# A change to a kernel

A Trainium2 kernel in raw Bass. Each change is traced through the code before it is run; then its result is given, and at the end why.

## The inputs

From the reference program:

~~~python
kernel_name = 'mk_decoder_postln_d1_seqx_r2_21c912'
~~~

The reference program's inputs, by name, type and shape:

~~~text
x: float32 [4, 2048, 512]
ctx_1024: float32 [4, 154, 512]
mask_Bx1x1xS2_ik0: int32 [4, 1, 1, 154]
L0_attn_W_qk: float32 [512, 512]
L0_attn_W_v: float32 [512, 512]
L0_attn_alibi_slope: float32 [1]
L0_xattn_Wv: float32 [512, 512]
L0_xattn_Wk: float32 [512, 512]
L0_xattn_Wq: float32 [512, 512]
L0_xattn_Wo: float32 [512, 512]
L0_ffn_Wv: float32 [512, 512]
L0_ffn_bv: float32 [512]
L0_ffn_Wg: float32 [8, 512]
L0_ffn_bg: float32 [8]
L0_ffn_Wp: float32 [8, 8, 512]
L0_ffn_alpha: float32 []
L0_ffn_g_r: float32 [8]
L0_ffn_b_r: float32 [8]
L0_ffn_g_c: float32 [8]
L0_ffn_b_c: float32 [8]
L0_ffn_W1: float32 [8, 32, 512]
L0_ffn_b1: float32 [8, 32]
L0_ffn_W2: float32 [8, 512, 32]
L0_ffn_b2: float32 [8, 512]
~~~

## The kernel

This version passes the check below. Parts that the changes do not touch are left out, as marked.

~~~python
from contextlib import ExitStack
import concourse.bass as bass
from concourse import mybir
P = 128
B, S, D = 4, 2048, 512
C = D // P
NT = S // P
CTX = 154
CREM = CTX - P
Q = 32
HEADS, DH = 16, 32
E, INNER, PV = 8, 32, 8
EPS = 1e-5
GW = E + E * PV + E * INNER
# ... lines 15 to 17 left out
FROM_ONE = 1
# ... lines 19 to 25 left out
def product(pe, out, left, right, start, stop, skip=False):
    (lh, ll), (rh, rl) = left, right
    pe.matmul(out, ll, rh, start=start, stop=False, skip_group_check=skip)
    pe.matmul(out, lh, rl, start=False, stop=False, skip_group_check=skip)
    return pe.matmul(out, lh, rh, start=False, stop=stop, skip_group_check=skip)
class Chain:
    def __init__(self, engine, sem, per_pass, before=0):
        self.engine, self.sem, self.per_pass, self.n, self.before = engine, sem, per_pass, 0, before
# ... lines 34 to 37 left out
class Weight:
    def __init__(self, nc, scope, name, dram):
        rows, n = dram.shape
        self.chunks, self.dram = rows // P, dram
        self.taken = self.chunks + (name == "w2")
        shape = [P, self.chunks, n]
        self.high = scope.enter_context(nc.sbuf_tensor(f"post_{name}_hi", shape, F32R))
        with ExitStack() as first:
            self.whole = first.enter_context(nc.sbuf_tensor(f"post_{name}", shape, F32))
        self.low = scope.enter_context(nc.sbuf_tensor(f"post_{name}_lo", shape, F32R))
        self.pair = self.high, self.low
# ... lines 49 to 53 left out
    def take_high(self, act, c):
        act.wait_ge(self.loaded, 16)
        act.activation(self.high[:, c, :], self.whole[:, c, :], ACT.Copy).then_inc(self.high_taken, 1)
    def take_low(self, dve, c):
        dve.wait_ge(self.high_taken, c + 1)
        dve.tensor_tensor(self.low[:, c, :], self.whole[:, c, :], self.high[:, c, :].bitcast(F32),
                          ALU.subtract).then_inc(self.low_taken, 1)
    def low_rows_into_high(self, dve, c, rows):
        dve.wait_ge(self.low_taken, self.chunks)
        dve.tensor_copy(self.high[rows, c, :], self.low[rows, c, :].bitcast(F32)).then_inc(self.low_taken, 1)
    def wait_split(self, pe):
        pe.wait_ge(self.low_taken, self.taken)
class TurnedRows:
    def __init__(self, nc, scope, dram):
        self.dram = dram
        self.tiles = [scope.enter_context(nc.sbuf_tensor(f"post_x1T_{part}", [P, 16, C, Q], F32R)) for part in ("hi", "lo")]
        self.landed = scope.enter_context(nc.semaphore("p_x1T_in"))
        self.rows_stored = [scope.enter_context(nc.semaphore(f"a_stored{i}")) for i in range(2)]
        self.stored = [scope.enter_context(nc.semaphore(f"a_x1T_stored{i}")) for i in range(2)]
    def load(self, sp, g):
        for part in range(2):
            tiles = self.dram[part][bass.ds(g, 1)].rearrange("g j t (a k) n -> j k (g t a) n", a=4)
            for j in range(4):
                sp.dma_start(self.tiles[part][Q * j:Q * j + Q].bitcast(F32).rearrange("k m c n -> k m (c n)"), tiles[j]) \
                  .then_inc(self.landed, 16)
def attention_part(nc, xT, ident, ready, turned, ctx, fold, x_rows, xT_tiles, wqk_d, wvT_d, slope_d, x1_d):
    NCH = [(i + 4) // 4 for i in range(NT)]
    CUM = [sum(NCH[:i]) for i in range(NT + 1)]
    ROWS = CUM[NT]
    def scored(i, k):
        last, single = NCH[i] - 1, i % 4 == 0 and i > 0
        start = 512 * k - (P if single and k == last else 0)
        end = min(512 * (k + 1) - (P if single and k == last - 1 else 0), (i + 1) * P)
        return start, end - start
    def step(name, *at, ahead=False):
        return (name, ahead, *at)
    def weighted(i, between):
        n = NCH[i]
        steps = [step("pT", i, 0)] + between[0]
        for k in range(n):
            steps += [step("pT", i, k + 1)] * (k + 1 < n) + [step("pv", i, k)]
            steps += [step("out", i)] * (k == n - 1)
            steps += between[1] if k == 0 else between[2] if k == n - 2 else []
        return steps + between[3]
    LEAD = 3
    PAIRS = (NT - 2) // 2
    def loop_steps(more):
        def turn(i):
            return [step("xt", i)] * (i >= 0)
        def high(i):
# ... lines 104 to 127 stand in the diff
        between[2] = [*high(NT - 2), *between[2], *low(NT - 2)]
# ... lines 129 to 137 stand in the diff
        before = sum(KINDS[other] * len(uses[ring][other]) for other in list(KINDS)[:list(KINDS).index(kind)])
        count = len(uses[ring][kind])
        n = before + uses[ring][kind].index(key)
        if KINDS[kind] == 1:
            return n // per
        assert count % 2 == 0
        return i * (count // per) + n // per
    def bank_of(ring, kind, key):
        return position(ring, kind, 0, key) % 2
    with ExitStack() as scope:
        def sb(name, shape, dt=F32):
            return scope.enter_context(nc.sbuf_tensor("attn_" + name, shape, dt))
        def sem(name):
            return scope.enter_context(nc.semaphore(name))
        def split(name, shape):
            return sb(name + "_hi", shape, F32R), sb(name + "_lo", shape, F32R)
        NB = B * CTX
        with ExitStack() as early:
            def early_sb(name, shape, dt=F32):
                return early.enter_context(nc.sbuf_tensor("ctx_" + name, shape, dt))
            ctx_sb = early_sb("ctx", [P, C, NB])
            ctx_wk = early_sb("wk", [P, C, D])
            ctx_wv = early_sb("wv", [P, C, D])
            ctx_kT = early_sb("kT_all", [P, B, C, CTX])
            ctx_vm = early_sb("vm_all", [P, B, D])
            ctx_vr = early_sb("vr_all", [P, B, C, P])
            mask_in = early_sb("mask_in", [1, B, CTX], I32)
            mask_row = early_sb("mask_row", [1, B, CTX])
            folded = early_sb("folded", [P, C, GW])
            fold_bv = early_sb("fold_bv", [P, C])
            fold_bg = early_sb("fold_bg", [1, GW])
        v = split("v", [P, NT, D])
        wqk = split("wqk", [P, C, D])
        wv = split("wv", [P, C, D])
# ... lines 172 to 182 stand in the diff
        row_sum = sb("row_sum", [P, 2])
        inv_sum = sb("inv_sum", [P, 1])
        stats = sb("stats", [P, 6])
        moments = sb("moments", [P, 2])
        spread = sb("spread", [P, 1])
        rstd = sb("rstd", [P, 1])
        minus_half = sb("minus_half", [P, 1])
        eps = sb("eps", [P, 1])
        unused = sb("unused", [P, 4])
        scores = [scope.enter_context(nc.psum_tensor(f"scores{i}", [P, 512], F32)) for i in range(4)]
        trp = [scope.enter_context(nc.psum_tensor(f"a_trp{i}", [P, 512], F32)) for i in range(2)]
        mmp = [scope.enter_context(nc.psum_tensor(f"a_mmp{i}", [P, 512], F32)) for i in range(2)]
        bank = scores + trp + mmp
# ... lines 196 to 213 left out
        x_in_full = [sem(f"a_x_in_full{i}") for i in range(2)]
        xT_hi = sem("a_xT_hi")
        xT_lo = sem("a_xT_lo")
        res_full = [sem(f"a_res_full{i}") for i in range(2)]
        stored, x1T_stored, x1T_d = turned.rows_stored, turned.stored, turned.dram
        tr_full = sem("a_tr_full")
        tr_hi = sem("a_tr_hi")
# ... lines 221 to 226 stand in the diff
        s_free = sem("a_s_free")
        max_ready = sem("a_max_ready")
        exp_done = sem("a_exp_done")
        pv_done = sem("a_pv_done")
        moments_ready = sem("a_moments_ready")
        spread_ready = sem("a_spread_ready")
        rstd_ready = sem("a_rstd_ready")
# ... lines 234 to 236 left out
        x1T_ready = sem("a_x1T_ready")
# ... lines 238 to 240 left out
        def iterations(engine, body):
            body("first", 0, 0)
            with engine.Fori(0, B - 1) as i:
                body("loop", i, i)
            body("last", B - 1, 0)
        def taken(engine, ring, kind, i, key):
            k = bank_of(ring, kind, key)
            engine.wait_ge((tr_free if ring == "tr" else mm_free)[k], position(ring, kind, i, key, 2) + FROM_ONE)
            return (trp if ring == "tr" else mmp)[k]
        def out_of_bank(engine, ring, kind, i, key):
            k = bank_of(ring, kind, key)
            engine.wait_ge((tr_free if ring == "tr" else mm_free)[k], position(ring, kind, i, key, 2) + (FROM_ONE + 1))
        stage = [probs[i][:].rearrange("p (c n) -> p c n", c=C) for i in range(2)]
        @block.sync
        def _(sp):
# ... lines 256 to 268 left out
            with sp.Fori(0, B) as b:
                for j in range(NT):
                    sp.wait_ge(xT_lo, b * NT + (FROM_ONE + max(j - 1, 0)))
                    sp.dma_start(x_in[j % 2][:], xT_tiles[bass.ds(b * NT + j, 1)].rearrange("a p n -> p (a n)")) \
                      .then_inc(x_in_full[j % 2], 16)
            sp.wait_ge(s_full, B * ROWS + FROM_ONE)
            sp.wait_ge(v_full, B * NT)
            ready[0].load(sp)
            for k in range(2):
                sp.wait_ge(x1T_stored[k], 32 * (4 // 2) + 16)
            turned.load(sp, 0)
# ... lines 280 to 282 left out
        def _(pool):
            pool.memset(ctx_vr[:], 0.0).then_inc(c_preset, 1)
            pool.memset(ident[:], 0.0).then_inc(constants, 1)
            pool.wait_ge(constants, 1)
            pool.affine_select(out=ident[:], in_=ident[:], compare_op=ALU.not_equal, fill=1.0, base=0,
# ... lines 288 to 292 left out
            pool.tensor_scalar(bias[:], bias[:], slope[:, 0:1], None, ALU.mult).then_inc(constants, 1)
# ... lines 294 to 302 left out
            pool.wait_ge(c_mask_made, 1)
            pool.dma_start(ctx["mask_d"].rearrange("(a b) n -> a b n", a=1), mask_row[:]).then_inc(c_stored, 16)
            pool.wait_ge(c_k_kept, 8)
            pool.dma_start(ctx["kT_d"].rearrange("b p n -> p b n"), ctx_kT[:].rearrange("p b c n -> p b (c n)")) \
                .then_inc(c_stored, 16)
            pool.wait_ge(c_v_kept, B)
            pool.dma_start(ctx["vm_d"].rearrange("b p n -> p b n"), ctx_vm[:]).then_inc(c_stored, 16)
            pool.dma_start(ctx["vr_d"].rearrange("b p n -> p b n"), ctx_vr[:].rearrange("p b c n -> p b (c n)")) \
                .then_inc(c_stored, 16)
            for k, free in enumerate((*stored, *x1T_stored)):
                pool.dma_start(unused[:, k:k + 1], slope_d.broadcast_to([P, 1])).then_inc(free, 16)
            with pool.Fori(0, B) as b:
                for i in range(NT + 1):
                    if i < NT:
                        pool.wait_ge(stored[i % 2], 16 * (b * (NT // 2) + i // 2) + 16)
                        if i > 1:
                            pool.wait_ge(x1t_ready, b * NT + i - 1)
                        pool.sem_inc(passed, 1)
                        pool.dma_start(res[i % 2][:], x_rows[bass.ds(b * NT + i, 1)].rearrange("a p n -> p (a n)")) \
                            .then_inc(res_full[i % 2], 16)
                    if i > 0:
                        pool.wait_ge(moments_ready, b * NT + i)
                        pool.tensor_tensor(spread[:], moments[:, 1:2], eps[:], ALU.add).then_inc(spread_ready, 1)
                        pool.wait_ge(spread_ready, b * NT + i)
                        pool.tensor_tensor(rstd[:], spread[:], minus_half[:], ALU.pow).then_inc(rstd_ready, 1)
                        pool.wait_ge(x1_ready, b * NT + i)
                        pool.sem_inc(passed, 1)
                        pool.dma_start(x1_d[bass.ds(b * NT + i - 1, 1)].rearrange("a p n -> p (a n)"),
                                       res[(i - 1) % 2][:]).then_inc(stored[(i - 1) % 2], 16)
                    for j in [i - 2] * (i > 1) + [i - 1] * (i == NT):
                        pool.wait_ge(x1T_ready, b * NT + j + 1)
                        for part in range(2):
                            pool.dma_start(x1T_d[part][bass.ds(b * (NT // 4) + j // 4, 1), :, j % 4].rearrange("g j p n -> p (g j) n"),
                                           x1T_out[j % 2][part][:].bitcast(F32).rearrange("p j c n -> p j (c n)")) \
                                .then_inc(x1T_stored[j % 2], 16)
            pool.wait_ge(c_stored, 96)
        @block.tensor
        def _(pe):
            pe.wait_ge(fold_loaded, 64)
            for h in range(C):
                for d in range(C):
                    mm = pe.matmul(bank[4 + h][:, 0:GW], stage[0][:, d, h * P:(h + 1) * P], stage[1][:, d, 0:GW],
                                   start=(d == 0), stop=(d == C - 1))
                mm.then_inc(fold_full, 1)
            for d in range(C):
                mm = pe.matmul(bank[3][0:1, 0:GW], fold_bv[:, d:d + 1], stage[1][:, d, 0:GW],
                               start=(d == 0), stop=(d == C - 1))
            mm.then_inc(fold_full, 1)
            pe.wait_ge(c_loaded, 32)
            for c in range(C):
                for pair in range(2):
                    if (c, pair) == (1, 1):
                        pe.wait_ge(fold_kept, C + 1)
                    for e in range(C):
                        mm = pe.matmul(bank[2 * c + pair][:, 0:2 * CTX], ctx_wk[:, e, c * P:(c + 1) * P],
                                       ctx_sb[:, e, pair * 2 * CTX:(pair + 1) * 2 * CTX],
                                       start=(e == 0), stop=(e == C - 1))
                    mm.then_inc(c_k_full, 1)
            pe.wait_ge(c_wv_loaded, 16)
            for b in range(B):
                for part, at, n in ((0, b * CTX, P), (1, b * CTX + P, CREM)):
                    pe.wait_ge(c_k_kept, b + 4 * part + 1)
                    for e in range(C):
                        mm = pe.matmul(bank[b + 4 * part][0:n, :], ctx_sb[:, e, at:at + n], ctx_wv[:, e, :],
                                       start=(e == 0), stop=(e == C - 1))
                mm.then_inc(c_v_full, 1)
            pe.wait_ge(weight_lo, 1)
            pe.wait_ge(constants, 2)
            for free in (s_full, pv_done):
                pe.sem_inc(free, FROM_ONE)
            def body(kind, batch, n):
                for key in PLANS[kind]:
                    what, ahead, i, *part = key
# ... lines 376 to 401 stand in the diff
                        pe.wait_ge(exp_done, b * NT + i + 1)
                        out = taken(pe, "tr", kind, n, key)
                        for t in range(min(4, i + 1 - 4 * k)):
                            at = (4 * k + t) * P
                            last = pe.transpose(out[:, t * P:(t + 1) * P], probs[i % 2][:, at:at + P], ident[:])
                        last.then_inc(tr_full, 1)
                    elif what == "pv":
                        if k == 0:
                            out_pv = taken(pe, "mm", kind, n, key)
                            if i > 0:
                                out_of_bank(pe, "mm", kind, n, ("v", False, i))
                        out_of_bank(pe, "tr", kind, n, ("pT", False, i, k))
                        for t in range(min(4, i + 1 - 4 * k)):
                            last = product(pe, out_pv[:], [h[:, t * P:(t + 1) * P] for h in pT[(CUM[i] + k) % 2]],
                                           [h[:, 4 * k + t, :] for h in v], 4 * k + t == 0, 4 * k + t == i)
                        last.then_inc(pv_done, 1)
                    elif what == "v":
                        if kind == "first":
                            pe.wait_ge(weight_lo, 2)
                        pe.wait_ge(xT_lo, b * NT + (FROM_ONE + i + 1))
                        out = taken(pe, "mm", kind, n, key)
                        for c in range(C):
                            last = product(pe, out[:], [t[:, c, i * P:(i + 1) * P] for t in xT],
# ... lines 425 to 431 stand in the diff
        def _(act):
            for h in range(C):
                act.wait_ge(fold_full, h + 1)
                act.activation(folded[:, h, :], bank[4 + h][:, 0:GW], ACT.Copy).then_inc(fold_kept, 1)
            for c in range(C):
                for pair in range(2):
                    act.wait_ge(c_k_full, 2 * c + pair + 1)
                    act.activation(ctx_kT[:, 2 * pair:2 * pair + 2, c, :],
                                   bank[2 * c + pair][:, 0:2 * CTX].rearrange("p (b n) -> p b n", b=2),
                                   ACT.Copy).then_inc(c_k_kept, 1)
            for w, pair in enumerate((wqk, wv)):
                act.wait_ge(weight_in, 16 * (w + 1))
                act.activation(pair[0][:], stage[w], ACT.Copy).then_inc(weight_hi, 1)
            def body(kind, batch, n):
                for key in PLANS[kind]:
                    what, ahead, i, *part = key
                    b = batch + 1 if ahead else batch
                    if what == "xT":
                        act.wait_ge(x_in_full[i % 2], 16 * (b * (NT // 2) + i // 2 + 1))
                        act.wait_ge(s_full, b * ROWS + FROM_ONE)
                        act.activation(xT[0][:, :, i * P:(i + 1) * P], x_in[i % 2][:].rearrange("p (c n) -> p c n", c=C),
                                       ACT.Copy).then_inc(xT_hi, 1)
                    elif what == "v":
                        if kind == "first":
                            act.wait_ge(c_stored, 96)
# ... lines 457 to 469 stand in the diff
                        act.wait_ge(pv_done, b * ROWS + (FROM_ONE + max(m - 1, 0)))
                        act.wait_ge(tr_full, position("tr", kind, n, key) + 1)
                        w = min(512, (i + 1) * P - k * 512)
                        act.activation(pT[m % 2][0][:, 0:w], trp[bank_of("tr", kind, key)][:, 0:w], ACT.Copy) \
# ... lines 474 to 479 stand in the diff
                        ready[0].take_high(act, i)
                    elif what == "exps":
                        act.wait_ge(max_ready, b * NT + i + 1)
                        act.activation(probs[i % 2][:, 0:(i + 1) * P], probs[i % 2][:, 0:(i + 1) * P], ACT.Exp,
                                       bias=neg_max[:, i % 2:i % 2 + 1],
                                       accum_out=row_sum[:, i % 2:i % 2 + 1]).then_inc(exp_done, 1)
            iterations(act, body)
        @block.vector
        def _(dve):
            dve.sem_inc(xT_lo, FROM_ONE)
# ... lines 490 to 492 left out
            for w, pair in enumerate((wqk, wv)):
                dve.wait_ge(weight_hi, w + 1)
                dve.tensor_tensor(pair[1][:], stage[w], pair[0][:].bitcast(F32), ALU.subtract).then_inc(weight_lo, 1)
            dve.wait_ge(weight_lo, 2)
            dve.wait_ge(c_mask_loaded, 16)
            dve.tensor_scalar(mask_row[:], mask_in[:], 0, NEG, ALU.is_equal, ALU.mult).then_inc(c_mask_made, 1)
            dve.wait_ge(c_preset, 1)
            for b in range(B):
# ... lines 501 to 503 left out
                for r in range(4):
                    last = dve.tensor_copy(ctx_vr[32 * r:32 * r + CREM, b, :, r * DH:(r + 1) * DH], src[:, :, r, :])
                last.then_inc(c_v_kept, 1)
            dve.wait_ge(c_k_kept, 8)
            dve.wait_ge(c_v_kept, B)
            for free in (*tr_free, *mm_free, s_free):
                dve.sem_inc(free, FROM_ONE)
            def body(kind, batch, n):
                chain = Chain(dve, chain_sem, NT * 2)
                if kind != "first":
                    dve.wait_ge(constants, 7)
                for key in PLANS[kind]:
                    what, ahead, i, *part = key
                    b = batch + 1 if ahead else batch
                    r = res[i % 2]
                    if what == "xT":
                        dve.wait_ge(xT_hi, b * NT + i + 1)
                        dve.tensor_tensor(xT[1][:, :, i * P:(i + 1) * P],
                                          x_in[i % 2][:].rearrange("p (c n) -> p c n", c=C),
                                          xT[0][:, :, i * P:(i + 1) * P].bitcast(F32), ALU.subtract).then_inc(xT_lo, 1)
                    elif what == "v":
                        k = bank_of("mm", kind, key)
# ... lines 526 to 536 stand in the diff
                        w = min(512, (i + 1) * P - part[0] * 512)
                        dve.wait_ge(tr_hi, position("tr", kind, n, key) + 1)
                        dve.tensor_tensor(pT_lo[:, 0:w], trp[k][:, 0:w], pT_hi[:, 0:w].bitcast(F32),
                                          ALU.subtract).then_inc(tr_free[k], 1)
                    elif what == "scores":
                        k = part[0]
                        start, w = scored(i, k)
                        at = S - (i + 1) * P + start
                        dve.wait_ge(s_full, b * ROWS + (FROM_ONE + CUM[i] + k + 1))
                        dve.sem_inc(passed, 1)
                        dve.tensor_tensor_reduce(probs[i % 2][:, start:start + w], scores[k][:, 0:w],
                                                 bias[:, at:at + w], 1.0, CUT, ALU.add, ALU.max,
                                                 chunk_max[:, k:k + 1]).then_inc(s_free, 1)
                        if k == NCH[i] - 1:
                            dve.wait_ge(s_free, b * ROWS + (FROM_ONE + CUM[i + 1]))
                            dve.tensor_reduce(neg_max[:, i % 2:i % 2 + 1], chunk_max[:, 0:NCH[i]], X, ALU.max,
                                              negate=True).then_inc(max_ready, 1)
                    elif what == "out":
                        k = bank_of("mm", kind, ("pv", False, i, 0))
                        chain.link(dve.reciprocal(inv_sum[:], row_sum[:, i % 2:i % 2 + 1]), b)
                        dve.wait_ge(res_full[i % 2], 16 * (b * (NT // 2) + i // 2 + 1))
                        dve.wait_ge(pv_done, b * ROWS + (FROM_ONE + CUM[i + 1]))
                        dve.scalar_tensor_tensor(r[:], mmp[k][:], inv_sum[:, 0:1], r[:],
                                                 ALU.mult, ALU.add).then_inc(mm_free[k], 1)
                        out_of_bank(dve, "mm", kind, n, ("pv", False, i, 0))
# ... lines 562 to 566 left out
                    elif what == "x1":
                        dve.wait_ge(rstd_ready, b * NT + i + 1)
                        dve.tensor_scalar(r[:], r[:], moments[:, 0:1], rstd[:, 0:1],
                                          ALU.subtract, ALU.mult).then_inc(x1_ready, 1)
                    elif what == "xt":
                        dve.wait_ge(x1_ready, b * NT + i + 1)
                        dve.wait_ge(x1T_stored[i % 2], 32 * (b * (NT // 2) + i // 2) + 16)
                        blocks = x1T_out[i % 2][1][:].bitcast(F32)
                        dve.transpose(blocks.rearrange("p j c n -> p c j n"),
                                      r[:].rearrange("p (c j n) -> p c j n", c=C, j=4)).then_inc(x1t_ready, 1)
                    elif what == "xl":
                        dve.wait_ge(x1T_hi_ready, b * NT + i + 1)
                        high, low = x1T_out[i % 2]
                        dve.tensor_tensor(low[:], low[:].bitcast(F32), high[:].bitcast(F32),
                                          ALU.subtract).then_inc(x1T_ready, 1)
                assert chain.n in (0, chain.per_pass)
            iterations(dve, body)
def post_part(nc, ident, ready, turned, wg_d, w2_d, x1_d, kT_d, vm_d, vr_d, mask_d, bg_d, alpha_d, gain_d, shift_d, out_d):
# ... lines 585 to 588 left out
    TR = T * P
    KINDS = {"Q": 1, "QAW": 1, "QAM": 1, "QAMF": G - 3, "AMF": 1, "MF": 1, "F": 1}
    SCHEDULE = """
        pT.0.0 pT.0.1 xq.3 norm.1 qe.3 ranks pT.0.2 scores.2 values wo.0 gate_exp exps.2.0 wa.0 wo.1 exps.2.1 wa.1 res.0 split.0
        pT.1.0 pT.1.1 wo.2 norm.2 res.1 weigh pT.1.2 x2.0 scores.3 wa.2 wo.3 x2.1 exps.3.0 inv.0 pv.0 wa.3 exps.3.1 om.0 oT.0
        pT.2.0 pT.2.1 yv.0 norm.3 res.2 res.3 rows pT.2.2 x2.2 hT.0 scores.4 x2T.0 yw.0 ye.0 x2.3 exps.4.0 exps.4.1 split.1
        pT.3.0 pT.3.1 gate.0 norm.4 ga.0 ys.0 yv.1 pT.3.2 hT.1 scores.5 x2T.1 yw.1 ye.1 y.0 inv.1 pv.1 exps.5.0 exps.5.1 om.1 oT.1
        pT.4.0 pT.4.1 yv.2 norm.5 ys.1 hT.2 pT.4.2 scores.6 x2T.2 yw.2 ye.2 y.1 gate.1 exps.6.0 ga.1 exps.6.1
        pT.5.0 pT.5.1 yv.3 norm.6 ys.2 hT.3 pT.5.2 scores.7 x2T.3 yw.3 ye.3 y.2 inv.2 pv.2 exps.7.0 exps.7.1 om.2 oT.2 split.2
# ... lines 598 to 600 left out
    LAST = {
# ... lines 602 to 612 left out
    APART = ("MF", "F")
    FILL = """
# ... lines 615 to 629 left out
    def plan(kind):
        steps = [step for step in LAST.get(kind, FILL if kind in ("QAW", "QAM") else SCHEDULE).split()
# ... lines 632 to 636 left out
    PLANS = {kind: plan(kind) for kind in KINDS}
    uses = {ring: {kind: [s for s in plan if s[0] in names and not (s[0] == "yv" and kind in APART)]
# ... lines 639 to 643 left out
    def position(ring, kind, i, key, per=1):
        n, count = before_kind(ring, kind) + uses[ring][kind].index(key), len(uses[ring][kind])
        if KINDS[kind] == 1:
            return n // per
        assert count % per == 0
        return i * (count // per) + n // per
    def bank_of(ring, kind, key):
        return (before_kind(ring, kind) + uses[ring][kind].index(key)) % 2
# ... lines 652 to 655 left out
    with ExitStack() as scope:
        def sb(name, shape, dt=F32):
            return scope.enter_context(nc.sbuf_tensor("post_" + name, shape, dt))
        def sem(name):
            return scope.enter_context(nc.semaphore("p_" + name))
        def split(name, shape):
            return sb(name + "_hi", shape, F32R), sb(name + "_lo", shape, F32R)
# ... lines 663 to 665 left out
        x1T, x1T_in = turned.tiles, turned.landed
# ... lines 667 to 673 left out
        qT = sb("qT", [P, C, TR])
        probs = [sb(f"probs{i}", [P, HALF, CTX]) for i in range(2)]
        probs_end = [sb(f"probs_end{i}", [P, HALF, 32]) for i in range(2)]
        pT = sb("pT", [P, 5, TR])
# ... lines 678 to 692 left out
        before = sb("before", [P, E, E])
# ... lines 694 to 729 left out
        scores = scope.enter_context(nc.psum_tensor("p_scores", [P, 4, 512], F32))
        trp = [scope.enter_context(nc.psum_tensor(f"p_trp{i}", [P, 512], F32)) for i in range(2)]
        mmp = [scope.enter_context(nc.psum_tensor(f"p_mmp{i}", [P, 512], F32)) for i in range(2)]
# ... lines 733 to 740 left out
        tr_full = sem("tr_full")
        tr_hi = sem("tr_hi")
        tr_free = [sem(f"tr_free{i}") for i in range(2)]
        mm_full = sem("mm_full")
        mm_free = [sem(f"mm_free{i}") for i in range(2)]
# ... lines 746 to 784 left out
        def high_taken(engine, kind, i, *key):
            engine.wait_ge(tr_hi, position("hi", kind, i, key) + 1)
        def product_out(engine, kind, i, *key):
            k, n = bank_use("mm", kind, i, *key)
            engine.wait_ge(mm_free[k], n + 1)
# ... lines 790 to 799 left out
        def _(sp):
# ... lines 801 to 808 left out
            def load_keys(g):
                b = g // (NT // T)
                sp.dma_start(mask_row[:], mask_d[bass.ds(b, 1)].broadcast_to([P, CTX])).then_inc(keys_in, 16)
                sp.dma_start(kT[:].rearrange("p c n -> p (c n)"),
                             kT_d[bass.ds(b, 1)].rearrange("a p n -> p (a n)")).then_inc(keys_in, 16)
            def load_values(g):
                b = g // (NT // T)
                sp.dma_start(vm[:], vm_d[bass.ds(b, 1)].rearrange("a p n -> p (a n)")).then_inc(values_in, 16)
# ... lines 817 to 838 left out
            for k in range(2):
                sp.wait_ge(turned.rows_stored[k], 16 * B * NT // 2 + 16)
                sp.wait_ge(turned.stored[k], 32 * B * NT // 2 + 16)
# ... lines 842 to 848 left out
        def _(pool):
# ... lines 850 to 865 left out
            for c in range(C):
                square_part = ready[2].whole[:, c, c * P:(c + 1) * P]
                pool.tensor_tensor(square_part, square_part, ident[:], ALU.add).then_inc(identity_added, 1)
            def body(kind, q, a, m, f, i):
                for what, *at in PLANS[kind]:
                    t = at[0] if at else 0
                    if what == "norm":
# ... lines 873 to 875 left out
                        pool.tensor_tensor(probs_end[k][:, :, 0:CREM], probs[k][:, :, P:CTX],
                                           ones[:].unsqueeze(2).broadcast_to([P, HALF, CREM]),
                                           ALU.mult).then_inc(probs_ready, 1)
# ... lines 879 to 901 left out
                    elif what == "weigh":
# ... lines 903 to 905 left out
                        pool.tensor_tensor(h, h, half_w[:].unsqueeze(3).broadcast_to([P, T, E, INNER]),
                                           ALU.mult).then_inc(hid_ready, 1)
# ... lines 908 to 932 left out
        def _(pe):
            def body(kind, q, a, m, f, i):
                def tr_bank(*key):
                    k, n = bank_use("tr", kind, i, *key)
                    pe.wait_ge(tr_free[k], n)
                    return trp[k]
                def mm_bank(*key):
                    k, n = bank_use("mm", kind, i, *key)
                    pe.wait_ge(mm_free[k], n)
                    return mmp[k]
                def tr_out(*key):
                    k, n = bank_use("tr", kind, i, *key)
                    pe.wait_ge(tr_free[k], n + 1)
                def turn(src, chunks, *key):
                    out = tr_bank(*key)
                    for c in range(chunks):
                        last = pe.transpose(out[:, c * P:(c + 1) * P], src[:, c * P:(c + 1) * P], ident[:])
                    last.then_inc(tr_full, 1)
# ... lines 951 to 954 left out
                for what, *numbers in PLANS[kind]:
                    at, *part = numbers or (0,)
                    if what == "xq":
# ... lines 958 to 960 left out
                        for c in range(C):
                            last = product(pe, out[:], [h[:, c, at * P:(at + 1) * P] for h in wq],
                                           [h[:, :, c, :] for h in x1T], c == 0, c == C - 1)
                        last.then_inc(mm_full, 1)
                    elif what == "scores":
# ... lines 966 to 972 left out
                        for t2 in range(2):
                            t = 2 * pair + t2
                            for r in range(4):
                                rows = slice(32 * r, 32 * r + 32)
                                last = pe.matmul(scores[:, r, t2 * CTX:(t2 + 1) * CTX],
                                                 qT[rows, c, t * P:(t + 1) * P], kT[rows, c, :],
                                                 start=True, stop=True, skip_group_check=True)
                        last.then_inc(s_full, 1)
                    elif what == "pT":
# ... lines 982 to 987 left out
                        if k < 2:
                            for r in range(4):
                                last = pe.transpose(out[:, r * P:(r + 1) * P], probs[at % 2][:, 4 * k + r, 0:P], ident[:])
                        else:
                            ends = probs_end[at % 2][:].rearrange("p j n -> p (j n)")
                            for t2 in range(2):
                                last = pe.transpose(out[:, t2 * P:(t2 + 1) * P], ends[:, t2 * P:(t2 + 1) * P], ident[:])
                        last.then_inc(tr_full, 1)
                    elif what == "inv":
                        pe.wait_ge(inv_spread, a * NH + 2 * at + 2)
                        out = tr_bank(what, at)
                        for t in range(T):
                            heads = inv_wide[:, (2 * at + t // 2) % 4, t % 2].rearrange("p r n -> p (r n)")
                            last = pe.transpose(out[:, t * P:(t + 1) * P], heads, ident[:])
                        last.then_inc(tr_full, 1)
                    elif what == "pv":
                        if at == 0:
                            pe.wait_ge(values_in, 32 * (a + 1))
                        turned = dict(bank_use("tr", kind, i, "pT", 2 * at + 1, k) for k in range(3))
                        for k, n in turned.items():
                            pe.wait_ge(tr_free[k], n + 1)
# ... lines 1009 to 1015 left out
                    elif what == "wo":
# ... lines 1017 to 1019 left out
                        for c in range(C):
                            last = product(pe, out[:], [h[:, c, at * P:(at + 1) * P] for h in oT], [h[:, c, :] for h in wo],
                                           c == 0, c == C - 1)
                        last.then_inc(mm_full, 1)
                    elif what == "x2T":
                        pe.wait_ge(x2_ready, m * T + (FROM_ONE + at + 1))
                        turn(x2[:, at, :], C, what, at)
                    elif what == "gate":
                        tr_out("x2T", at)
                        out = mm_bank(what, at)
                        for c in range(C):
                            last = product(pe, out[:, 0:GW], [h[:, c, :] for h in x2T[at]], [h[:, c, :] for h in wg],
                                           c == 0, c == C - 1)
                        last.then_inc(mm_full, 1)
# ... lines 1034 to 1046 left out
                    elif what == "yw":
# ... lines 1048 to 1051 left out
                        last = pe.matmul(out, hT[at % 2][0][:, 2, :], w2[0][:, 2, :], start=False, stop=True)
                        if kind in APART:
                            last.then_inc(y_full, 1)
                        else:
                            last.then_inc(mm_full, 1)
            iterations(pe, body)
        @block.scalar
        def _(act):
            def body(kind, q, a, m, f, i):
                def high(out, chunks, *key):
                    k, n = use("tr", kind, i, *key)
                    act.wait_ge(tr_full, n + 1)
                    act.activation(out, trp[k][:, 0:chunks * P].rearrange("p (c n) -> p c n", c=chunks),
                                   ACT.Copy).then_inc(tr_hi, 1)
# ... lines 1066 to 1069 left out
                if kind == "QAM":
                    act.wait_ge(small_in, 64)
                    act.activation(alpha[:], alpha[:], ACT.Tanh, scale=0.5).then_inc(alpha_tanh, 1)
                for what, *numbers in PLANS[kind]:
                    at, *part = numbers or (0,)
                    if what == "pT":
                        k, u = use("tr", kind, i, what, at, *part)
                        act.wait_ge(tr_full, u + 1)
                        pair = at % 2
                        if part[0] < 2:
                            t = 2 * pair + part[0]
                            act.activation(pT[:, 0:4, t * P:(t + 1) * P],
                                           trp[k][:].rearrange("p (r n) -> p r n", r=4), ACT.Copy).then_inc(tr_free[k], 1)
                        else:
                            act.activation(pT[:, 4, 2 * pair * P:(2 * pair + 2) * P], trp[k][:, 0:2 * P], ACT.Copy) \
                               .then_inc(tr_free[k], 1)
# ... lines 1086 to 1089 left out
                    elif what == "exps":
                        g = q if at < 2 else a
                        act.wait_ge(s_out, g * NH + at + 1)
                        for j in range(4 * part[0], 4 * part[0] + 4):
                            head = probs[at % 2][:, j, :]
                            act.activation(head, head, ACT.Exp, bias=shift[:, at % 2, j:j + 1],
                                           scale=float(DH) ** -0.5,
# ... lines 1097 to 1100 left out
                    elif what == "x2":
                        act.wait_ge(offset_a_ready, m * T + at + 1)
                        act.activation(x2[:, at, :], x2[:, at, :], ACT.Identity, bias=offset_a[:, at:at + 1],
                                       scale=rstd_a[:, at:at + 1]).then_inc(x2_ready, 1)
# ... lines 1105 to 1138 left out
        def _(dve):
            def body(kind, q, a, m, f, i):
# ... lines 1141 to 1150 left out
                def low(out, hi, chunks, what, at):
                    k, _ = use("tr", kind, i, what, at)
                    high_taken(dve, kind, i, what, at)
                    dve.tensor_tensor(out, trp[k][:, 0:chunks * P].rearrange("p (c n) -> p c n", c=chunks),
                                      hi.bitcast(F32), ALU.subtract).then_inc(tr_free[k], 1)
# ... lines 1156 to 1303 left out
def build(nc, a):
    def scratch(name, shape, dt=F32):
        return nc.dram_tensor(name, shape, dt, kind="Internal").ap()
# ... lines 1307 to 1315 left out
    with ExitStack() as scope:
        ident = scope.enter_context(nc.sbuf_tensor("ident", [P, P], F32))
        with ExitStack() as first:
            xT = [first.enter_context(nc.sbuf_tensor(f"attn_xT_{part}", [P, C, S], F32R)) for part in ("hi", "lo")]
        ready = [Weight(nc, scope, name, a[key]) for name, key in
                 (("wq", "xattn_wqT"), ("wo", "xattn_woT"), ("wv", "ffn_wvT"))]
        turned = TurnedRows(nc, scope, [scratch(f"x1T_{part}", [B * NT // 4, 4, 4, P, P]) for part in ("hi", "lo")])
# ... lines 1323 to 1367 left out
~~~

## The check

Each version is built for the chip and then run in the instruction-level simulator with its race detector on. The run must end, and the outputs must be finite and agree with the reference within bounds. A version can fail by a data race, a semaphore race, a deadlock, NaN or inf, wrong values, a read of memory that it has not written, or a refusal by the build. The simulator fills memory that was never written with NaN and refuses most reads of bytes that still belong to an earlier tile.

## Change 1, to the kernel above

~~~diff
--- before.py
+++ after.py
@@ -104,24 +104,31 @@
             return [step("xh", i)] * (i >= 0)
         def low(i):
             return [step("xl", i)] * (i >= 0)
+        def value(*at):
+            return [step("v", i) for i in at]
+        def query(h, i):
+            return [step("q", (i + 1) // 2, h)]
         steps = []
         for i in range(NT):
             steps += [step("scores", i, k) for k in range(NCH[i])]
             steps += [step("x1", i - 2)] * (i > 1)
             splits = [step("xT", j) for j in (2 * i + LEAD, 2 * i + LEAD + 1) if j < NT]
-            vs = [[step("v", 2 * i + 1)], [step("v", 2 * i + 2)]] if i < PAIRS else [[], []]
             if i == 0:
-                steps += [step("exps", 0), *splits, step("q", 1), *vs[0], step("qT", 1), *vs[1]]
-            elif i < NT - 1:
-                turned = [*vs[0], step("qT", i + 1)]
-                steps += weighted(i - 1, ([step("exps", i), *splits, step("q", i + 1), *turn(i - 2)],
-                                          [*turned, *high(i - 2)], [], [*vs[1], *low(i - 2)]))
+                steps += [step("exps", 0), *splits, *value(1, 2)]
+            elif i == NT - 1:
+                ahead = [[step("xT", j, ahead=True)] if more else [] for j in range(LEAD)]
+                steps += weighted(i - 1, ([step("exps", i), *value(i), *ahead[0], *turn(i - 2)],
+                                          [*ahead[1], *high(i - 2)], [*ahead[2], *low(i - 2)], []))
+            elif i % 2:
+                steps += weighted(i - 1, ([step("exps", i), *splits, *query(0, i), *turn(i - 2)],
+                                          [*query(1, i), *high(i - 2)], [],
+                                          [*value(*[3 * (i // 2) + 3] * (i < 6)), *low(i - 2)]))
             else:
-                ahead = [[step("xT", j, ahead=True)] if more else [] for j in range(LEAD)]
-                steps += weighted(i - 1, ([step("exps", i), step("v", i), *ahead[0], *turn(i - 2)],
-                                          [*ahead[1], *high(i - 2)], [*ahead[2], *low(i - 2)], []))
+                first, second = (3 * (i // 2) + 1, [3 * (i // 2) + 2]) if i < 6 else (i // 2 + 7, [])
+                steps += weighted(i - 1, ([step("exps", i), *splits, *value(first), *turn(i - 2)],
+                                          [*value(*second), *high(i - 2)], [], low(i - 2)))
         if more:
-            between = [[step(name, 0, ahead=True)] for name in ("q", "qT", "v")] + [[]]
+            between = [[step("q", 0, 0, ahead=True)], [step("q", 0, 1, ahead=True)], [step("v", 0, ahead=True)], []]
         else:
             between = [[], [step("w", 0)], [step("w", 1)], [step("w", 2), step("w", 3)]]
         between[1] = [step("x1", NT - 2), *turn(NT - 2), *between[1]]
@@ -129,9 +136,9 @@
         between[3] = [step("x1", NT - 1), *turn(NT - 1), *between[3], *high(NT - 1), *low(NT - 1)]
         return steps + weighted(NT - 1, between)
     KINDS = {"first": 1, "loop": B - 1, "last": 1}
-    PLANS = {"first": [step("xT", j) for j in range(LEAD)] + [step("q", 0), step("v", 0), step("qT", 0)],
+    PLANS = {"first": [step("xT", j) for j in range(LEAD)] + [step("q", 0, 0), step("q", 0, 1), step("v", 0)],
              "loop": loop_steps(True), "last": loop_steps(False)}
-    uses = {"tr": {kind: [s for s in plan if s[0] in ("qT", "pT")] for kind, plan in PLANS.items()},
+    uses = {"tr": {kind: [s for s in plan if s[0] == "pT"] for kind, plan in PLANS.items()},
             "mm": {kind: [s for s in plan if s[0] in ("q", "v") or (s[0] == "pv" and s[-1] == 0)]
                    for kind, plan in PLANS.items()}}
     def position(ring, kind, i, key, per=1):
@@ -172,11 +179,11 @@
         bias = sb("alibi", [P, S])
         probs = [sb(f"probs{i}", [P, S]) for i in range(2)]
         pT = [split(f"pT{i}", [P, 512]) for i in range(2)]
-        qT = split("qT", [P, C, P])
-        q_row = sb("q_row", [P, D])
+        qT = split("qT", [P, C, 2 * P])
         x_in = [sb(f"x_in{i}", [P, D]) for i in range(2)]
         res = [sb(f"res{i}", [P, D]) for i in range(2)]
-        x1T_out = [split(f"x1T{i}", [P, 4, C, Q]) for i in range(2)]
+        x1T_high = sb("x1T_hi", [P, 4, C, Q], F32R)
+        x1T_out = [(x1T_high, sb(f"x1T{i}_lo", [P, 4, C, Q], F32R)) for i in range(2)]
         slope = sb("slope", [P, 1])
         chunk_max = sb("chunk_max", [P, 4])
         neg_max = sb("neg_max", [P, 2])
@@ -221,6 +228,7 @@
         tr_free = [sem(f"a_tr_free{i}") for i in range(2)]
         v_full = sem("a_v_full")
         q_full = sem("a_q_full")
+        q_hi = sem("a_q_hi")
         v_hi = sem("a_v_hi")
         mm_free = [sem(f"a_mm_free{i}") for i in range(2)]
         s_full = sem("a_s_full")
@@ -376,26 +384,24 @@
                     b = batch + 1 if ahead else batch
                     k = part[0] if part else 0
                     if what == "q":
-                        pe.wait_ge(xT_lo, b * NT + (FROM_ONE + i + 1))
+                        pe.wait_ge(xT_lo, b * NT + (FROM_ONE + 2 * i + 2))
                         out = taken(pe, "mm", kind, n, key)
-                        for c in range(C):
-                            last = product(pe, out[:], [t[:, c, i * P:(i + 1) * P] for t in xT],
-                                           [t[:, c, :] for t in wqk], c == 0, c == C - 1)
+                        for half in range(2):
+                            e = 2 * k + half
+                            for c in range(C):
+                                last = product(pe, out[:, half * 2 * P:(half + 1) * 2 * P],
+                                               [t[:, c, e * P:(e + 1) * P] for t in wqk],
+                                               [t[:, c, 2 * i * P:(2 * i + 2) * P] for t in xT], c == 0, c == C - 1)
                         last.then_inc(q_full, 1)
-                    elif what == "qT":
-                        out_of_bank(pe, "mm", kind, n, ("q", ahead, i))
-                        out = taken(pe, "tr", kind, n, key)
-                        for c in range(C):
-                            last = pe.transpose(out[:, c * P:(c + 1) * P], q_row[:, c * P:(c + 1) * P], ident[:])
-                        last.then_inc(tr_full, 1)
                     elif what == "scores":
-                        if k == 0 and i > 0:
-                            out_of_bank(pe, "tr", kind, n, ("qT", False, i))
+                        if k == 0 and i > 0 and i % 2 == 0:
+                            for h in range(2):
+                                out_of_bank(pe, "mm", kind, n, ("q", False, i // 2, h))
                         earlier = CUM[i - 1] + k + 1 if i > 0 and k < NCH[i - 1] else 0
                         pe.wait_ge(s_free, b * ROWS + (FROM_ONE + earlier))
                         start, w = scored(i, k)
                         for c in range(C):
-                            last = product(pe, scores[k][:, 0:w], [t[:, c, :] for t in qT],
+                            last = product(pe, scores[k][:, 0:w], [t[:, c, i % 2 * P:(i % 2 + 1) * P] for t in qT],
                                            [t[:, c, start:start + w] for t in xT], c == 0, c == C - 1)
                         last.then_inc(s_full, 1)
                     elif what == "pT":
@@ -425,7 +431,8 @@
                                            [t[:, c, :] for t in wv], c == 0, c == C - 1)
                         last.then_inc(v_full, 1)
                 if kind != "last":
-                    out_of_bank(pe, "tr", kind, n, ("qT", kind == "loop", 0))
+                    for h in range(2):
+                        out_of_bank(pe, "mm", kind, n, ("q", kind == "loop", 0, h))
                     out_of_bank(pe, "mm", kind, n, ("v", kind == "loop", 0))
             iterations(pe, body)
         @block.scalar
@@ -457,13 +464,11 @@
                         act.wait_ge(v_full, b * NT + i + 1)
                         act.activation(v[0][:, i, :], mmp[bank_of("mm", kind, key)][:], ACT.Copy).then_inc(v_hi, 1)
                     elif what == "q":
-                        act.wait_ge(q_full, b * NT + i + 1)
-                        k = bank_of("mm", kind, key)
-                        act.activation(q_row[:], mmp[k][:], ACT.Copy, scale=float(D) ** -0.5).then_inc(mm_free[k], 1)
-                    elif what == "qT":
-                        act.wait_ge(tr_full, position("tr", kind, n, key) + 1)
-                        act.activation(qT[0][:], trp[bank_of("tr", kind, key)][:].rearrange("p (c n) -> p c n", c=C),
-                                       ACT.Copy).then_inc(tr_hi, 1)
+                        h = part[0]
+                        act.wait_ge(q_full, b * NT + 2 * i + h + 1)
+                        act.activation(qT[0][:, 2 * h:2 * h + 2, :],
+                                       mmp[bank_of("mm", kind, key)][:].rearrange("p (c n) -> p c n", c=2),
+                                       ACT.Copy, scale=float(D) ** -0.5).then_inc(q_hi, 1)
                     elif what == "pT":
                         k = part[0]
                         m = CUM[i] + k
@@ -474,6 +479,7 @@
                            .then_inc(tr_hi, 1)
                     elif what == "xh":
                         act.wait_ge(x1t_ready, b * NT + i + 1)
+                        act.wait_ge(x1T_stored[(i + 1) % 2], 32 * (b * (NT // 2) + (i + 1) // 2) + 16)
                         high, low = x1T_out[i % 2]
                         act.activation(high[:], low[:].bitcast(F32), ACT.Copy).then_inc(x1T_hi_ready, 1)
                     elif what == "w":
@@ -526,11 +532,13 @@
                         dve.wait_ge(v_hi, b * NT + i + 1)
                         dve.tensor_tensor(v[1][:, i, :], mmp[k][:], v[0][:, i, :].bitcast(F32), ALU.subtract) \
                            .then_inc(mm_free[k], 1)
-                    elif what == "qT":
-                        k = bank_of("tr", kind, key)
-                        dve.wait_ge(tr_hi, position("tr", kind, n, key) + 1)
-                        dve.tensor_tensor(qT[1][:], trp[k][:].rearrange("p (c n) -> p c n", c=C),
-                                          qT[0][:].bitcast(F32), ALU.subtract).then_inc(tr_free[k], 1)
+                    elif what == "q":
+                        k, h = bank_of("mm", kind, key), part[0]
+                        dve.wait_ge(q_hi, b * NT + 2 * i + h + 1)
+                        dve.scalar_tensor_tensor(qT[1][:, 2 * h:2 * h + 2, :],
+                                                 mmp[k][:].rearrange("p (c n) -> p c n", c=2), float(D) ** -0.5,
+                                                 qT[0][:, 2 * h:2 * h + 2, :].bitcast(F32),
+                                                 ALU.mult, ALU.subtract).then_inc(mm_free[k], 1)
                     elif what == "pT":
                         k = bank_of("tr", kind, key)
                         pT_hi, pT_lo = pT[(CUM[i] + part[0]) % 2]
~~~

### Trace

1. Hunks in order.
 - Plan: `value`, `query` are added. Steps "q" become one per pair of tiles and half h, and "qT" goes. The v steps move. `between` for `more` becomes q(0,0), q(0,1), v(0).
 - `PLANS["first"]` gets both q halves. `uses["tr"]` keeps only pT.
 - Buffers: `qT` doubles to [P, C, 2P], `q_row` goes, and the high half of `x1T_out` is one tile for both parities.
 - Semaphore `q_hi` is new.
 - PE: q writes a transposed product into an mm bank. The scores slice `qT` by i % 2 and wait on mm. The end-of-body waits follow.
 - ACT: q copies to `qT[0]` and raises `q_hi`. "xh" waits on the other parity's `x1T_stored`.
 - DVE: q subtracts and raises `mm_free[k]`.

2. Space per partition. `qT`: two tensors of 4·256·4 = 4096 B, against 2048 each before, so +4096. `q_row` gives back 2048 and one high tile (4·4·32·4 = 2048) the same. The net is zero.

3. Are all v and pairs produced once and in order? i=0: v1, v2. i=1: 3. i=2: 4, 5. i=3: 6. i=4: 7, 8. i=5: 9. i=6: 10. i=8: 11. i=10: 12. i=12: 13. i=14: 14. i=15: 15. v0 comes from "first" or ahead. The order is rising, so `v_full, b * NT + i + 1` matches. Odd i = 1..13 gives pairs 1..7. pv(i) runs in step i+1, and v(i) always stands earlier (v14 in step 14, pv14 in step 15). Nothing is missing.

4. Is the q product right? The stationary is `t[:, c, e * P:(e + 1) * P]` of `wqk`, [128,128]; the moving is 256 columns of `xT`; the output is 128 × 256, with block e = 2k + half in the rows. ACT stores it at `qT[0][:, 2 * h:2 * h + 2, :]`, so chunk index equals e. The scores contract chunk c of `qT` with chunk c of `xT`, as before. Two groups share one bank, but the first has finished when the second starts. The PSUM page of the Trainium skill says a first matmul clears the bits and leaves the data, so the first half survives.

5. Can `qT` be overwritten while the scores still read it? Pair (i+1)//2 is produced at odd i, after scores(i) in PE order. `q_full` is raised by a later matmul, and the TensorE page of the Trainium skill has matmuls complete in program order. The ACT write, which waits on `q_full`, therefore follows those reads. On the read side, scores of even i wait for both halves through `out_of_bank(pe, "mm", kind, n, ("q", False, i // 2, h))`, and i=0 is served by the waits at the end of the body. For odd i the same pair was already awaited.

6. Does q(0) ahead have its xT? It waits xT_lo ≥ (b·16 + 1 + 2), tiles 0 and 1; step 15 splits tiles 0, 1, 2 ahead, earlier in the plan. This is satisfied. The DVE `scalar_tensor_tensor` takes one PSUM input, an immediate and one SBUF input, within the one-PSUM-input limit. The ACT read and the DVE read of the bank are ordered by `q_hi`.

7. Is the shared high tile safe? xh(i) waits `x1T_stored[(i + 1) % 2]` ≥ 32·(8b + (i+1)//2) + 16, which is the end of tile i-1's two stores plus the initial 16. i=1: parity 0, 48, tile 0 done. i=0, b=1: parity 1, 272, all eight odd tiles done. That store itself waited `x1T_ready`, so xl(i-1) has read the tile.
 Can the wait block? Pool stores tile i-1 in its trip i+1, after x1_ready of tile i, which xt(i) already needed. At i=15, trip 16 stores 14 before it waits for 15. No cycle here.

8. Now the mm ring. Uses are q, v and `pv` with k = 0, alternating over two banks in plan order. `taken` for use n waits `mm_free[n % 2]` ≥ n//2 + 1, so use n needs the release of use n-2. q and v are released at their own DVE steps, but pv only at "out", which waits `pv_done` for `CUM[i + 1]`, that is for the last pv of the tile. So between pv(i,0) and out(i) at most one other mm use may stand. Is that kept?
 - Odd i: `between[1]` has q(1,·) only; `between[2]` is empty. One use.
 - Even i: `value(*second)` gives at most one.
 - i = 15, weighted(14): v15 lies in `between[0]`, before pv(14,0). None between.
 - Loop end, weighted(15), n = 4: pT0, q(0,0); pT1, pv0, then `between[1]` with q(0,1); pT2, pv1; pT3, pv2, then `between[2]` at k == 2 with v(0); then pv3, out. Here there are two.

9. The numbers for that tail. The loop has 16 q + 16 v + 16 pv = 48 mm uses, so the `count % 2` assertion holds. "first" has 3. The last four indices are q(0,0) 44, pv(15,0) 45, q(0,1) 46, v(0) 47. With before = 3, pv(15,0) is n = 48, bank 0; q(0,1) is 49, bank 1; v(0) is 50, bank 0.
 v(0) waits mm_free[0] ≥ 50//2 + 1 = 26. In the first loop pass `mm_free[0]` holds 1 from `FROM_ONE` plus the releases of uses 0, 2, ..., 46, which are 24: 25 in all. The 26th must come from pv(15), at DVE's "out" for i = 15.

10. Can that release arrive? DVE's "out" waits `pv_done` ≥ b·ROWS + 1 + 40, and the last increment comes from PE's pv(15,3), which follows v(0) in the same PE program. DVE is also held before it: its own v(0) step waits `v_hi`, which ACT raises after `v_full` from the blocked v(0). No other instruction adds to `mm_free[0]`. PE waits on DVE and DVE on PE, in every schedule, during the first loop pass.
 The old plan had q, qT, v there, and qT used the tr ring, so only v stood between pv(15,0) and out.

11. Does anything fail before that point? Steps 2 to 7 show no race, unwritten read or illegal operand in the first batch. The tr ring keeps 40 uses per pass, even, and its pT steps take and release in order. The "first" plan's three uses fit the two banks, since q and v release at once.

12. Weighing: the one fault found is certain, the circular wait of v(0) ahead on the bank that pv(15) still holds. It is met in batch 0 with all earlier work clean, so the forecast is a hang.

Verdict before the run: it deadlocks (chance of passing: 3 in 100).

### Result

The version deadlocked.

~~~text
DeadlockException: Deadlock detected!
simulate(): machine quiescent with 46 timeline(s) still parked — deadlock:
  core 0 I-12883: parked on SemWait { wait: SyncWait { sync_type: semaphore, id: 135, ant_name: Some("a_xT_lo"), wait_mode: sem_ge_reg, wait_value: None, wait_reg: Some("SP_tmp_110") }, receive_overhead_ns: 0 }
  core 0 I-2933: parked on SemWait { wait: SyncWait { sync_type: semaphore, id: 146, ant_name: Some("a_mm_free0"), wait_mode: sem_ge_reg, wait_value: None, wait_reg: Some("PE_tmp_2930") }, receive_overhead_ns: 29 }
~~~

## Trying a fix

Steps 8 to 10 found this fault. `a_mm_free0` with register `PE_tmp_2930` is the tensor engine's wait for 26 in v(0) ahead, while the semaphore holds 25. The other printed wait, `a_xT_lo` in `SP_tmp_110`, is the input loader starved behind it.

~~~diff
--- before.py
+++ after.py
@@ -129,5 +129,5 @@
                                           [*value(*second), *high(i - 2)], [], low(i - 2)))
         if more:
-            between = [[step("q", 0, 0, ahead=True)], [step("q", 0, 1, ahead=True)], [step("v", 0, ahead=True)], []]
+            between = [[step("q", 0, 0, ahead=True)], [step("q", 0, 1, ahead=True)], [], [step("v", 0, ahead=True)]]
         else:
             between = [[], [step("w", 0)], [step("w", 1)], [step("w", 2), step("w", 3)]]
~~~

v(0) now follows pv(15,3) and "out" for tile 15, so its 26th count needs nothing behind it. Ring order stays q, pv, q, v, and the counts and banks are unchanged. `v` tile 0 is overwritten only after the last pv has read it; an earlier place would break that. The vector engine reaches v(0) after x1 and xt of tile 15, which need only Pool's finished work. The remaining risk is a later fault in the shared high tile or left-out lines. Chance of passing: 88 in 100.

The patched version passed the check.

The run confirms that the hang is gone and that no other fault shows in any pass; the patched version was not run on a chip. The patch cures the fault and keeps the change, but v(0) now has to wait for "out" of tile 15.

Two phrases of the forecast are false. "an earlier place would break that": `v` tile 0 is read only in pv(15,0) there, so `between[2]` kept that too. "need only Pool's finished work": x1 waits for Pool's `rstd` of tile 15.

## Why change 1 failed

The rule comes from the code: the mm ring has two banks, and a pv holds one from its first chunk to "out". At most one other use may be taken in that span of the plan, which the tensor, scalar and vector engines all walk in order. Before the change, "qT" drew on the tr ring and kept the span within this limit. A chip would hang too, since these waits are in the program itself.

The trace in hindsight. The forecast was right, for the right cause. Steps 8 to 10 decided it, and they hold. Recounting confirms 48 uses per pass, indices 44 to 47, 3 uses in "first" and `CUM[16]` = 40. The claim in step 10 that "No other instruction adds to `mm_free[0]`" holds for the printed lines; some vector-engine lines are left out. The message fits the wait on bank 0 but prints no value. The patch touches neither the shared high tile nor the transposed q, and the version passed with both.

To carry over. When steps on a two-bank ring are moved or split, count the uses between a long holder's take and its release, in program order. A second use in that span lands on the held bank. It hangs if the release needs a step that stands after that use, on the engine that takes the bank or on an engine that waits for the use.
